# A change to a kernel

A Trainium2 kernel in Tile for eight cores. Each change is traced through the code before it is run; then its result is given, and at the end why.

## The inputs

From the reference program:

~~~python
kernel_name = 'mk_audio_tower_d1_tok_aud1d512_r4_9e9fda'
~~~

The reference program's inputs, by name, type and shape, before any split over the cores:

~~~text
x: bfloat16 [64, 5000]
L0_tok_weight: bfloat16 [16, 5000, 128]
L0_tok_bias: bfloat16 [16, 128]
L0_tok_mask: bfloat16 [5000, 128]
L0_ffn_gate_w: bfloat16 [8, 128]
L0_ffn_gate_b: bfloat16 [8]
L0_ffn_sw1: bfloat16 [2, 512, 128]
L0_ffn_sb1: bfloat16 [2, 512]
L0_ffn_sw2: bfloat16 [2, 128, 512]
L0_ffn_sb2: bfloat16 [2, 128]
L0_ffn_rw1: bfloat16 [8, 512, 128]
L0_ffn_rb1: bfloat16 [8, 512]
L0_ffn_rw2: bfloat16 [8, 128, 512]
L0_ffn_rb2: bfloat16 [8, 128]
~~~

## The kernel

This version passes the check below.

~~~python
import ml_dtypes
import numpy as np
from concourse import bass, mybir
from concourse.masks import make_identity
from concourse.libnrt import PhysicalAddress, get_dma_mask_from_physical, logical_to_physical_core_id
BF = mybir.dt.bfloat16
F32 = mybir.dt.float32
U32 = mybir.dt.uint32
ALU = mybir.AluOpType
ACTF = mybir.ActivationFunctionType
ENG = mybir.EngineType
AX = mybir.AxisListType
GROUPS = [list(range(8))]
NG = 625
PG, JG = 125, 5
PM = 112
BIG = 1e30
SUBS = tuple((e, 1) for e in range(16))
NP = 2
ORDER = {
    13: ((13, (0, 1, 2)),),
    14: ((14, (0, 1, 2)), (13, (3, 4)), (14, (3, 4))),
}
def input_shard_spec():
    g = ("core_a", "core_b", "hbm")
    q = ("core_b", "hbm")
    return {
        "x": (None, g),
        "L0_tok_weight": (None, g, None),
        "L0_tok_mask": (g, None),
        "L0_ffn_rw1": ("core_a", q, None),
        "L0_ffn_rw2": ("core_a", None, q),
        "L0_ffn_sw1": ("core_a", q, None),
        "L0_ffn_sw2": ("core_a", None, q),
        "L0_ffn_rb1": ("core_a", q),
        "L0_ffn_sb1": ("core_a", q),
    }
def _consts():
    a = np.zeros((128, 319), np.float32)
    p = np.arange(128)[:, None]
    q = np.arange(32)[None, :]
    a[:, 0:32] = np.where((p % 32) // 16 == q // 16, 0.0, BIG)
    a[:, 32:160] = np.eye(128) - 1.0 / 128
    b = a[:, 160:]
    for h in range(2):
        for r in range(8):
            for i in range(8):
                b[h * 64 + r * 8 + i, 15 + 2 * h + 16 * i] = 1.0
                b[h * 64 + r * 8 + i, 143 + 2 * i + h] = 1.0
    c = np.zeros((16, 128), np.float32)
    for e in range(16):
        c[e, e:128:16] = 1.0
    return [m.astype(ml_dtypes.bfloat16) for m in (a, c)]
def kernel(tc, ins, outs):
    nc = tc.nc
    out = outs[0]
    x_d, w_d, m_d = ins["x"], ins["L0_tok_weight"], ins["L0_tok_mask"]
    ca_d, cc_d = [nc.inline_tensor(m, name=f"kconst{i}") for i, m in enumerate(_consts())]
    with (
        tc.sbuf_pool(name="sb", bufs=1) as sb,
        tc.psum_pool(name="ps", bufs=1) as ps,
        tc.manual_schedule(engines={ENG.PE, ENG.Activation, ENG.DVE, ENG.SP, ENG.Pool}),
    ):
        def st(shape, dt, name):
            return sb.tile(shape, dt, name=name)
        def pt(shape, dt, name, tag):
            return ps.tile(shape, dt, name=name, tag=tag, bufs=1)
        ca = st([128, 319], BF, "ca")
        cb = ca[:, 160:319]
        cc_ = st([16, 128], BF, "cc_")
        idt = st([128, 128], BF, "idt")
        ident = idt[:]
        bigm = ca[:, 0:32]
        cent = ca[:, 32:160]
        x_s = st([64, NG], BF, "x_s")
        mask = st([PG, JG * 128], BF, "mask")
        wt = st([PG, 16, JG * 128], BF, "wt")
        wm = [st([PG, n, JG * 128], BF, f"wm{i}") for i, (_, n) in enumerate(SUBS)]
        part = [st([64, 256], BF, f"part{i}") for i in range(8)]
        got = [st([128, 256], BF, f"got{i}") for i in range(4)]
        fin = [st([128, 2, 2, 128], BF, f"fin{i}") for i in range(2)]
        zer = st([128, 512], BF, "zer")
        perm = st([128, 128], F32, "perm")
        xT = st([PG, JG, 64], BF, "xT")
        w1n = st([128, 5, 128], BF, "w1n")
        w2n = st([64, 5, 2, 128], BF, "w2n")
        w1c = st([128, 5, 128], BF, "w1c")
        w2a = st([128, 2, 128], BF, "w2a")
        w1a = st([128, 2, 128], BF, "w1a")
        wsh2 = st([128, 1, 2, 128], BF, "wsh2")
        wsh34 = st([128, 2, 2, 128], BF, "wsh34")
        wall = [st([128, 8, 2, 128], BF, f"wall{k}") for k in range(5)]
        tokb = st([16, 128], BF, "tokb")
        b2s = st([128, 128], BF, "b2s")
        gw = st([8, 128], BF, "gw")
        gwc = st([8, 128], BF, "gwc")
        gb = st([8, 1], BF, "gb")
        gwT = st([128, 8], BF, "gwT")
        wT = st([128, 32], BF, "wT")
        tT = st([128, 128], BF, "tT")
        t = st([128, 128], BF, "t")
        eps = st([128, 1], F32, "eps")
        iota = st([128, 8], F32, "iota")
        cwe = st([128, 32], BF, "cwe")
        cT = st([128, 128], BF, "cT")
        nc.vector.memset(zer[:], 0.0)
        make_identity(nc, idt[:])
        nc.vector.memset(eps[:], 1e-5)
        for f in fin:
            nc.vector.memset(f[:], 0.0)
        junk = st([128, 1], F32, "junk")
        nc.scalar.activation(junk[:], eps[:], ACTF.Sqrt)
        wt1 = pt([128, 512], F32, "wps", "W")
        def warm(wps, n, cols=512):
            for _ in range(n):
                nc.tensor.matmul(wps[:, 0:cols], zer[:, 0:128], zer[:, 0:cols], start=True, stop=True)
        with tc.collective(
            replica_groups=GROUPS,
            shared_outs=[g[:] for g in got] + [w[:] for w in wall + fin],
            sems=NP + 6,
        ) as cc:
            nc.sync.dma_start(out=mask[0:PM, :], in_=m_d[0 : PM * JG, :].rearrange("(p j) d -> p (j d)", j=JG))
            nc.scalar.dma_start(out=x_s[:], in_=x_d[:, :])
            nc.sync.dma_start(
                out=wt[PM:PG, :, :], in_=w_d[:, PM * JG : NG, :].rearrange("e (p j) d -> p e (j d)", j=JG)
            )
            nc.scalar.dma_start(
                out=mask[PM:PG, :], in_=m_d[PM * JG : NG, :].rearrange("(p j) d -> p (j d)", j=JG)
            )
            for e0, n in SUBS:
                for c0, c1 in ((0, 384), (384, 640)) if e0 >= 14 else ((0, 640),):
                    nc.sync.dma_start(
                        out=wt[0:PM, e0 : e0 + n, c0:c1],
                        in_=w_d[e0 : e0 + n, 0 : PM * JG, :].rearrange("e (p j) d -> p e (j d)", j=JG)[:, :, c0:c1],
                    )
            nc.sync.dma_start(out=ca[:], in_=ca_d[:, :])
            rw1, sw1 = ins["L0_ffn_rw1"], ins["L0_ffn_sw1"]
            rw2, sw2 = [ins[f"L0_ffn_{n}"].rearrange("e (p h) f -> p e h f", h=2) for n in ("rw2", "sw2")]
            nc.sync.dma_start(out=w1n[:, 0:2, :], in_=rw1[0:2].rearrange("e f d -> f e d"))
            nc.sync.dma_start(out=w2n[:, 0:2, :, :], in_=rw2[:, 0:2])
            nc.sync.dma_start(out=w1n[:, 2:4, :], in_=rw1[2:4].rearrange("e f d -> f e d"))
            nc.sync.dma_start(out=w1n[:, 4:5, :], in_=sw1.rearrange("e f d -> f e d"))
            nc.sync.dma_start(out=w2n[:, 2:4, :, :], in_=rw2[:, 2:4])
            nc.sync.dma_start(out=w2n[:, 4:5, :, :], in_=sw2)
            nc.gpsimd.dma_start(out=tokb[:], in_=ins["L0_tok_bias"][:, :])
            nc.gpsimd.dma_start(out=cc_[:], in_=cc_d[:, :])
            nc.gpsimd.dma_start(out=gw[:], in_=ins["L0_ffn_gate_w"][:, :])
            nc.gpsimd.dma_start(out=gb[:], in_=ins["L0_ffn_gate_b"][:].rearrange("(e a) -> e a", a=1))
            rb1 = ins["L0_ffn_rb1"].rearrange("(a e) f -> a e f", a=1)
            nc.gpsimd.dma_start(out=w1a[127:128, :, :], in_=rb1[:, 0:2, :])
            for w, k in ((wsh2, 2), (wsh34, 3)):
                nc.gpsimd.dma_start(out=w[127:128, 0:1, 0, :], in_=rb1[:, k : k + 1, :])
            nc.gpsimd.dma_start(
                out=wsh34[127:128, 1:2, 0, :], in_=ins["L0_ffn_sb1"].rearrange("(a e) f -> a e f", a=1)
            )
            nc.gpsimd.memset(tT[:], 1.0)
            nc.gpsimd.tensor_copy(
                perm[:].rearrange("k (h i) -> k h i", h=2), idt[:].rearrange("k (i h) -> k h i", h=2)
            )
            nc.gpsimd.memset(cwe[:], 0.0)
            nc.gpsimd.memset(cT[:], 0.0)
            nc.gpsimd.memset(cwe[:, 8:10], 1.0)
            nc.gpsimd.memset(b2s[:], 0.0)
            for g in range(4):
                n = 8 if g else 4
                for e in range(0, 8, n):
                    nc.sync.dma_start(
                        out=b2s[32 * g + e : 32 * g + e + n, :], in_=ins["L0_ffn_rb2"][e : e + n, :]
                    )
                nc.sync.dma_start(out=b2s[32 * g + 8 : 32 * g + 10, :], in_=ins["L0_ffn_sb2"][:, :])
            nc.gpsimd.iota(
                iota[:], pattern=[[1, 8]], base=0, channel_multiplier=0, allow_small_or_imprecise_dtypes=True
            )
            warm(wt1, 7)
            xps = pt([PG, JG, 64], BF, "xps", "A2")
            for j in range(JG):
                nc.tensor.transpose(xps[:, j, :], x_s[:, j : NG : JG], idt[0:64, 0:64])
            nc.scalar.copy(xT[:], xps[:])
            warm(wt1, 4)
            incs = {}
            pos = []
            for i, (e0, n) in enumerate(SUBS):
                for c0, c1 in ((0, 384), (384, 640)) if e0 >= 13 else ((0, 640),):
                    (nc.gpsimd if (e0, c0) == (13, 384) else nc.vector).tensor_tensor(
                        out=wm[i][:, :, c0:c1],
                        in0=wt[:, e0 : e0 + n, c0:c1],
                        in1=mask[:, c0:c1].unsqueeze(1).to_broadcast([PG, n, c1 - c0]),
                        op=ALU.mult,
                    )
                if e0 == 6:
                    h_ps = pt([128, 128], F32, "h_ps", "B")
                    hT_ps = pt([128, 128], F32, "hT_ps", "W")
                    nc.tensor.matmul(h_ps[:], cc_[:], tokb[:], start=True, stop=False)
                    nc.tensor.matmul(hT_ps[:], tokb[:], cc_[:], start=True, stop=True)
                pos.append(pt([64, n * 128], F32, f"po{i}", f"A{i % 3}"))
                for i2, js in ORDER.get(e0, ((i, range(JG)),)):
                    for j in js:
                        nc.tensor.matmul(
                            pos[i2][:], xT[:, j, :], wm[i2][:, :, j * 128 : (j + 1) * 128],
                            start=(j == 0), stop=(j == JG - 1),
                        )
                    if JG - 1 in js:
                        nc.scalar.copy(part[i2 // 2][:, (i2 % 2) * 128 : (i2 % 2) * 128 + 128], pos[i2][:])
                for q in {9: (4, 0, 1, 2, 3), 14: (5, 6), 15: (7,)}.get(e0, ()):
                    gq, hq = q // 2, q % 2
                    incs[q] = cc.remote_dma_broadcast_einops(
                        got[gq][64 * hq : 64 * hq + 64, :], part[q][:],
                        remote_sem=cc.sems[gq // 3], local_sem=cc.sems[NP + 4],
                        rearrange="R (S b) f -> S (R b) f", sizes=dict(S=8, b=8),
                    )
            hT_v = hT_ps[:].rearrange("d (b e) -> d b e", e=16)
            def consume(i):
                if i == 1:
                    cc.wait_inc(cc.sems[0], sum(incs[j] for j in range(6)), acquire=[g[:] for g in got[0:3]])
                elif i == 3:
                    cc.wait_inc(cc.sems[1], incs[6] + incs[7], acquire=[got[3][:]])
                es = [(4 * i + k, got[i][:, k * 128 : (k + 1) * 128]) for k in range(2)]
                for e, g in es:
                    nc.tensor.matmul(h_ps[:], cb[:, 15 - e : 143 - e], g, start=False, stop=(e == 13))
                for e, g in es:
                    nc.tensor.matmul(
                        hT_v[:, :, e : e + 3 : 2], g, cb[:, 143:159].rearrange("p (b h) -> p b h", h=2),
                        start=False, stop=True, skip_group_check=True,
                    )
            nc.vector.tensor_scalar(
                out=gwc[:], in0=gw[:], scalar1=gw[:, 127:128], scalar2=0.5, op0=ALU.subtract, op1=ALU.mult
            )
            nc.vector.tensor_scalar(out=gwc[:, 127:128], in0=gb[:], scalar1=0.5, scalar2=None, op0=ALU.mult)
            consume(1)
            consume(0)
            consume(2)
            for k in range(2):
                nc.vector.tensor_scalar(
                    out=w1c[:, k, :], in0=w1n[:, k, :], scalar1=w1n[:, k, 127:128], scalar2=None, op0=ALU.subtract
                )
            wp1 = pt([128, 2, 128], BF, "wp1", "A1")
            for k in range(2):
                nc.tensor.transpose(wp1[:, k, :], w1c[:, k, :], ident)
            wp2 = pt([128, 2, 128], BF, "wp2", "A2")
            for k in range(2):
                for hf in range(2):
                    nc.tensor.transpose(wp2[:, k, 64 * hf : 64 * hf + 64], w2n[:, k, hf, :], idt[0:64, 0:64])
            def perm2(ap):
                return ap.rearrange("f e (p h) -> f e h p", h=2)
            def unperm2(ap):
                return ap.rearrange("f e (h p) -> f e h p", h=2)
            nc.vector.tensor_copy(w1a[0:127, :, :], wp1[0:127, :, :])
            def share(k, src):
                incs[10 + k] = cc.remote_dma_broadcast_einops(
                    wall[k][:].rearrange("p r a d -> p r (a d)"), src.rearrange("p a d -> p (a d)"),
                    remote_sem=cc.sems[NP + max(k - 2, 0)], local_sem=cc.sems[NP + 4], repeat="R p f -> S p R f",
                )
            def center(k):
                nc.gpsimd.tensor_scalar(
                    out=w1c[:, k, :], in0=w1n[:, k, :], scalar1=w1n[:, k, 127:128], scalar2=None, op0=ALU.subtract
                )
            center(2)
            center(3)
            consume(3)
            gp = pt([128, 8], BF, "gp", "A0")
            nc.tensor.transpose(gp[:], gwc[:], idt[0:8, 0:8])
            bs1 = st([128, 6], F32, "bs1")
            mv1 = st([128, 2], F32, "mv1")
            hT = st([128, 128], BF, "hT")
            nc.scalar.copy(perm2(w2a[:]), unperm2(wp2[:]))
            nc.scalar.copy(hT[:], hT_ps[:])
            share(0, w2a[:])
            share(1, w1a[:])
            center(4)
            nc.vector.bn_stats(out=bs1[:], in_=h_ps[:])
            nc.vector.bn_aggr(out=mv1[:], in_=bs1[:])
            h = st([128, 128], F32, "h")
            nc.scalar.copy(h[:], h_ps[:])
            pq = st([128, 2], F32, "pq")
            nc.scalar.activation(pq[:, 0:1], mv1[:, 1:2], ACTF.Sqrt, bias=1e-5)
            nc.scalar.activation(pq[:, 1:2], mv1[:, 1:2], ACTF.Sqrt, scale=128.0)
            hm = st([128, 128], F32, "hm")
            nc.gpsimd.tensor_scalar(
                out=hm[:], in0=h[:], scalar1=mv1[:, 0:1], scalar2=None, op0=ALU.subtract
            )
            nc.scalar.activation(junk[:], eps[:], ACTF.Exp)
            wt2 = pt([128, 512], F32, "wt2", "W")
            hC_ps = pt([128, 128], F32, "hC_ps", "A1")
            nc.tensor.matmul(hC_ps[:], cent, hT[:], start=True, stop=True)
            warm(wt2, 2)
            hC = st([128, 128], BF, "hC")
            nc.vector.tensor_copy(hC[:], hC_ps[:])
            G = pt([128, 32], F32, "G", "A2")
            for g in range(4):
                sl = slice(32 * g, 32 * g + 32)
                nc.tensor.matmul(G[sl, :], hC[:, sl], hC[:, sl], start=True, stop=True, tile_position=(0, 32 * g))
            wpa = pt([128, 3, 128], BF, "wpa", "A0")
            wpb = pt([128, 3, 128], BF, "wpb", "B")
            for k in range(3):
                for hf in range(2):
                    nc.tensor.transpose(
                        wpb[:, k, 64 * hf : 64 * hf + 64], w2n[:, k + 2, hf, :], idt[0:64, 0:64]
                    )
            for k in range(3):
                nc.tensor.transpose(wpa[:, k, :], w1c[:, k + 2, :], ident)
            warm(wt2, 1)
            nc.scalar.copy(perm2(wsh2[:, :, 1, :]), unperm2(wpb[:, 0:1, :]))
            nc.vector.scalar_tensor_tensor(
                out=pq[:, 1:2], in0=pq[:, 0:1], scalar=1e-12, in1=pq[:, 1:2], op0=ALU.mult, op1=ALU.add
            )
            nc.vector.tensor_copy(gwT[:], gp[:])
            rq = st([128, 2], F32, "rq")
            nc.vector.reciprocal(out=rq[:], in_=pq[:])
            rrow = st([128, 32], F32, "rrow")
            nc.vector.transpose(out=rrow[:], in_=rq[:, 1:2].to_broadcast([128, 32]))
            P = st([128, 32], F32, "P")
            nc.vector.scalar_tensor_tensor(
                out=P[:], in0=G[:], scalar=rq[:, 1:2], in1=rrow[:], op0=ALU.mult, op1=ALU.mult
            )
            S = st([128, 32], F32, "S")
            nc.vector.scalar_tensor_tensor(
                out=S[:], in0=P[:], scalar=-1.0, in1=P[:], op0=ALU.mult, op1=ALU.mult
            )
            nc.tensor.matmul(wt2[0:32, 0:32], S[:], S[:], start=True, stop=True)
            warm(wt2, 1)
            warm(wt2, 1, 256)
            ns = st([128, 32], F32, "ns")
            nmx = st([128, 1], F32, "nmx")
            nc.vector.tensor_tensor_reduce(
                out=ns[:], in0=bigm, in1=S[:], scale=1.0, scalar=3e38, op0=ALU.add, op1=ALU.min,
                accum_out=nmx[:],
            )
            ew = st([128, 32], BF, "ew")
            rs = st([128, 1], F32, "rs")
            nc.scalar.activation(ew[:], ns[:], ACTF.Exp, bias=nmx[:], scale=-1.0)
            xl = st([128, 128], BF, "xl")
            nc.vector.tensor_scalar(
                out=xl[:], in0=hm[:], scalar1=rq[:, 0:1], scalar2=None, op0=ALU.mult
            )
            nc.vector.tensor_copy(wsh34[0:127, :, 0, :], wpa[0:127, 1:3, :])
            nc.vector.transpose(out=wT[:], in_=ew[:])
            nc.vector.reduce_sum(out=rs[:], in_=ew[:], axis=AX.X)
            nc.vector.tensor_copy(wsh2[0:127, 0, 0, :], wpa[0:127, 0, :])
            rr = st([128, 1], F32, "rr")
            hce = st([128, 129], F32, "hce")
            hc = hce[:, 0:128]
            nc.vector.tensor_scalar(
                out=hce[:, 128:129], in0=rs[:], scalar1=float(np.sqrt(128e-5)), scalar2=None, op0=ALU.mult
            )
            c_ps = pt([128, 128], F32, "c_ps", "A1")
            for g in range(4):
                sl = slice(32 * g, 32 * g + 32)
                nc.tensor.matmul(
                    c_ps[sl, :], wT[sl, :], xl[sl, :], start=True, stop=True, tile_position=(32 * g, 32 * g)
                )
            warm(wt2, 2)
            share(2, wsh2[:, 0, :, :])
            nc.vector.scalar_tensor_tensor(
                out=hc, in0=hm[:], scalar=rs[:], in1=c_ps[:], op0=ALU.mult, op1=ALU.add
            )
            sq = st([128, 129], F32, "sq")
            ssq = st([128, 1], F32, "ssq")
            nc.vector.tensor_tensor_reduce(
                out=sq[:], in0=hce[:], in1=hce[:], scale=1.0, scalar=0.0, op0=ALU.mult, op1=ALU.add,
                accum_out=ssq[:],
            )
            warm(wt2, 3)
            nc.vector.tensor_copy(perm2(wsh34[:, :, 1, :]), unperm2(wpb[:, 1:3, :]))
            for k in range(3, 5):
                share(k, wsh34[:, k - 3, :, :])
            sd = st([128, 1], F32, "sd")
            nc.scalar.activation(sd[:], ssq[:], ACTF.Sqrt, scale=1.0 / 128)
            r2 = st([128, 1], F32, "r2")
            nc.vector.reciprocal(out=r2[:], in_=sd[:])
            nc.vector.reciprocal(out=rr[:], in_=rs[:])
            nc.vector.tensor_scalar(out=t[:], in0=hc, scalar1=r2[:], scalar2=None, op0=ALU.mult)
            h2 = st([128, 128], F32, "h2")
            nc.vector.scalar_tensor_tensor(
                out=h2[:], in0=c_ps[:], scalar=rr[:], in1=h[:], op0=ALU.mult, op1=ALU.add
            )
            tT_ps = pt([128, 128], BF, "tT_ps", "W")
            nc.tensor.transpose(tT_ps[:], t[:], ident)
            oh = pt([128, 128], F32, "oh", "A2")
            nc.tensor.matmul(oh[:], perm[:], h2[:], start=True, stop=True)
            nc.vector.tensor_copy(
                tT[0:127, :].rearrange("d (h p) -> d h p", h=2),
                tT_ps[0:127, :].rearrange("d (p h) -> d h p", h=2),
            )
            lg_ps = pt([128, 8], F32, "lg_ps", "B")
            top = st([128, 8], F32, "top")
            idx = st([128, 8], U32, "idx")
            idf = st([128, 2], F32, "idf")
            th = st([128, 8], F32, "th")
            sel0 = st([128, 8], F32, "sel0")
            sel1 = st([128, 8], F32, "sel1")
            d1 = st([128, 8], F32, "d1")
            pe = st([128, 8], F32, "pe")
            se = st([128, 1], F32, "se")
            cw = st([128, 8], F32, "cw")
            def gate_a():
                nc.vector.max(out=top[:], in_=lg_ps[:])
            def gate_b():
                nc.vector.tensor_scalar(out=d1[:], in0=th[:], scalar1=1.0, scalar2=None, op0=ALU.add)
                nc.vector.max_index(out=idx[:], in_max=top[:], in_values=lg_ps[:])
                nc.vector.tensor_copy(idf[:], idx[:, 0:2])
                nc.vector.tensor_scalar(
                    out=sel0[:], in0=iota[:], scalar1=idf[:, 0:1], scalar2=None, op0=ALU.is_equal
                )
                nc.vector.tensor_scalar(
                    out=sel1[:], in0=iota[:], scalar1=idf[:, 1:2], scalar2=None, op0=ALU.is_equal
                )
                nc.vector.reciprocal(out=d1[:], in_=d1[:])
                nc.vector.tensor_tensor(out=sel0[:], in0=sel0[:], in1=sel1[:], op=ALU.add)
                nc.vector.tensor_scalar(
                    out=pe[:], in0=d1[:], scalar1=-0.5, scalar2=None, op0=ALU.add, op1=ALU.add, accum_out=se[:]
                )
                nc.vector.reciprocal(out=se[:], in_=se[:])
                for dst in (cwe[:, 0:8], cw[:]):
                    nc.vector.scalar_tensor_tensor(
                        out=dst, in0=pe[:], scalar=se[:], in1=sel0[:], op0=ALU.mult, op1=ALU.mult
                    )
            acc = [st([128, 128], F32, f"acc{a}") for a in range(2)]
            res = st([128, 128], BF, "res")
            hgs = {}
            def W1(k, r):
                return wall[1][:, r, k, :] if k < 2 else wall[k][:, r, 0, :]
            def W2(k, r):
                return wall[0][:, r, k, :] if k < 2 else wall[k][:, r, 1, :]
            def mm1(k):
                if k == 0:
                    cc.wait_inc(cc.sems[NP], sum(incs[10 + j] for j in range(3)), acquire=[w[:] for w in wall[0:3]])
                if k > 2:
                    cc.wait_inc(cc.sems[NP + k - 2], incs[10 + k], acquire=[wall[k][:]])
                cuts = {0: (0, 2, 8), 3: (0, 4, 8), 4: (0, 5, 7, 8)}.get(k, (0, 8))
                if k == 0:
                    hps = [pt([128, 2, 128], F32, "hp00", "W"), pt([128, 6, 128], F32, "hp01", "A0")]
                else:
                    hps = [pt([128, 8, 128], F32, f"hp{k}", f"A{k % 3}")]
                def hp(r0, r1):
                    if k == 0 and r0 >= 2:
                        return hps[1][:, r0 - 2 : r1 - 2, :]
                    return hps[0][:, r0:r1, :]
                for r in range(8):
                    if (k, r) == (0, 2):
                        nc.tensor.matmul(lg_ps[:], tT[:], gwT[:], start=True, stop=True)
                        gate_a()
                    nc.tensor.matmul(hp(r, r + 1)[:, 0, :], W1(k, r), tT[:], start=True, stop=True)
                for r0, r1 in zip(cuts, cuts[1:]):
                    hg = st([128, r1 - r0, 128], BF, f"hg{k}{r0}")
                    nc.scalar.activation(hg[:], hp(r0, r1), ACTF.Gelu)
                    for r in range(r0, r1):
                        hgs[k, r] = hg[:, r - r0, :]
                    if (k, r0) == (0, 0):
                        nc.scalar.activation(th[:], lg_ps[:], ACTF.Tanh, bias=top[:, 0:1], scale=-1.0)
            os_ = {}
            def mm2(k, pe_only=False, dve_only=False):
                if k < 4:
                    if not dve_only:
                        if k >= 2:
                            os_[k] = [
                                pt([128, 128], F32, f"o{k}{a}", tag)[:]
                                for a, tag in enumerate(("B", "A2") if k == 2 else ("W", "A0"))
                            ]
                        else:
                            o = pt([128, 2, 128], F32, f"o{k}", "BW"[k % 2])
                            os_[k] = [o[:, a, :] for a in range(2)]
                        for a in range(2):
                            for c in range(4):
                                nc.tensor.matmul(
                                    os_[k][a], hgs[k, 4 * a + c], W2(k, 4 * a + c),
                                    start=(c == 0), stop=(c == 3),
                                )
                    if pe_only:
                        return
                    o = os_[k]
                    for a in range(2):
                        e = 4 * a + k
                        if (k, a) == (0, 1):
                            nc.vector.tensor_scalar(
                                out=acc[1][:], in0=o[a], scalar1=cw[:, e : e + 1], scalar2=None, op0=ALU.mult
                            )
                        else:
                            dst = acc[a]
                            nc.vector.scalar_tensor_tensor(
                                out=dst[:], in0=o[a], scalar=cw[:, e : e + 1], in1=dst[:],
                                op0=ALU.mult, op1=ALU.add,
                            )
                    if k == 3:
                        nc.vector.tensor_tensor(out=acc[0][:], in0=acc[0][:], in1=acc[1][:], op=ALU.add)
                else:
                    for r in range(8):
                        nc.tensor.matmul(osh[:], hgs[k, r], W2(k, r), start=False, stop=(r == 7))
                    nc.vector.tensor_tensor(out=res[:], in0=osh[:], in1=acc[0][:], op=ALU.add)
            mm1(0)
            nc.vector.tensor_copy(acc[0][:], oh[:])
            mm1(1)
            mm1(2)
            gate_b()
            for g in range(4):
                sl = slice(32 * g, 32 * g + 32)
                nc.vector.transpose(out=cT[sl, sl], in_=cwe[sl, :])
            mm2(0, pe_only=True)
            mm1(3)
            mm2(0, dve_only=True)
            mm2(1)
            mm1(4)
            mm2(2)
            mm2(3)
            osh = pt([128, 128], F32, "osh", "B")
            nc.tensor.matmul(osh[:], cT[:], b2s[:], start=True, stop=False)
            mm2(4)
            cc.wait_inc(
                cc.sems[NP + 4], len(incs) * nc.gpsimd.remote_dma_broadcast_local_sem_inc,
                acquire_for_writing=[p[:] for p in part] + [w2a[:], w1a[:], wsh2[:], wsh34[:]],
                block_collective=True,
            )
            for arm in tc.SwitchCoreId([ENG.Pool], n=256):
                rank = arm.logical % 8
                node = arm.node_id_4
                if True:
                    dst = PhysicalAddress.from_phys(
                        logical_to_physical_core_id(arm.logical - rank, node), node_id=node
                    )
                    mask_ = get_dma_mask_from_physical(arm.pa.phys, dst.phys)
                    half = rank // 4
                    p0 = 64 * (rank % 2)
                    pieces = [
                        (
                            [bass.Src(res[64 * hf : 64 * hf + 64, :])],
                            [
                                bass.Dst(
                                    fin[half][p0 : p0 + 64, rank // 2 % 2, hf, :],
                                    rid=dst.rid, pnc=dst.pnc, write_sem=cc.sems[NP + (3, 5)[half]].sem,
                                )
                            ],
                        )
                        for hf in range(2)
                    ]
                    cc.remote_dma_fused([bass.RemoteDMATransfer(dma_engine_mask=mask_, pieces=pieces)])
                if not rank:
                    for i in range(2):
                        tot = 0
                        for r in range(4 * i, 4 * i + 4):
                            src = logical_to_physical_core_id(arm.logical + r, node)
                            tot += bin(get_dma_mask_from_physical(src, arm.pa.phys)).count("1")
                        cc.wait_inc(cc.sems[NP + (3, 5)[i]], tot, acquire=[fin[i][:]])
        o_v = out[:, :, :].flatten().rearrange("(i s q f) -> i q s f", i=2, s=2, q=128)
        for i in range(2):
            nc.sync.dma_start(out=o_v[i], in_=fin[i][:].rearrange("q s h d -> q s (h d)"))
~~~

## The check

Each version is built for the chip and then run in the instruction-level simulator with its race detector on. The run must end, and the outputs must be finite and agree with the reference within bounds. A version can fail by a data race, a semaphore race, a deadlock, NaN or inf, wrong values, a read of memory that it has not written, or a refusal by the build. The simulator fills memory that was never written with NaN and refuses most reads of bytes that still belong to an earlier tile. Tile gives a tile its slot at its first write; tiles of one tag take their slots in the order in which the code first writes them, while other ready work may be reordered; a deadlock over slots is found when the kernel is built.

## Change 1, to the kernel above

~~~diff
--- before.py
+++ after.py
@@ -250,12 +250,12 @@
                     wall[k][:].rearrange("p r a d -> p r (a d)"), src.rearrange("p a d -> p (a d)"),
                     remote_sem=cc.sems[NP + max(k - 2, 0)], local_sem=cc.sems[NP + 4], repeat="R p f -> S p R f",
                 )
-            def center(k):
-                nc.gpsimd.tensor_scalar(
+            def center(k, eng):
+                eng.tensor_scalar(
                     out=w1c[:, k, :], in0=w1n[:, k, :], scalar1=w1n[:, k, 127:128], scalar2=None, op0=ALU.subtract
                 )
-            center(2)
-            center(3)
+            center(2, nc.gpsimd)
+            center(3, nc.gpsimd)
             consume(3)
             gp = pt([128, 8], BF, "gp", "A0")
             nc.tensor.transpose(gp[:], gwc[:], idt[0:8, 0:8])
@@ -266,18 +266,14 @@
             nc.scalar.copy(hT[:], hT_ps[:])
             share(0, w2a[:])
             share(1, w1a[:])
-            center(4)
             nc.vector.bn_stats(out=bs1[:], in_=h_ps[:])
             nc.vector.bn_aggr(out=mv1[:], in_=bs1[:])
+            center(4, nc.vector)
             h = st([128, 128], F32, "h")
             nc.scalar.copy(h[:], h_ps[:])
             pq = st([128, 2], F32, "pq")
             nc.scalar.activation(pq[:, 0:1], mv1[:, 1:2], ACTF.Sqrt, bias=1e-5)
             nc.scalar.activation(pq[:, 1:2], mv1[:, 1:2], ACTF.Sqrt, scale=128.0)
-            hm = st([128, 128], F32, "hm")
-            nc.gpsimd.tensor_scalar(
-                out=hm[:], in0=h[:], scalar1=mv1[:, 0:1], scalar2=None, op0=ALU.subtract
-            )
             nc.scalar.activation(junk[:], eps[:], ACTF.Exp)
             wt2 = pt([128, 512], F32, "wt2", "W")
             hC_ps = pt([128, 128], F32, "hC_ps", "A1")
@@ -289,6 +285,12 @@
             for g in range(4):
                 sl = slice(32 * g, 32 * g + 32)
                 nc.tensor.matmul(G[sl, :], hC[:, sl], hC[:, sl], start=True, stop=True, tile_position=(0, 32 * g))
+            Gs = st([128, 32], F32, "Gs")
+            nc.gpsimd.tensor_copy(Gs[:], G[:])
+            hm = st([128, 128], F32, "hm")
+            nc.gpsimd.tensor_scalar(
+                out=hm[:], in0=h[:], scalar1=mv1[:, 0:1], scalar2=None, op0=ALU.subtract
+            )
             wpa = pt([128, 3, 128], BF, "wpa", "A0")
             wpb = pt([128, 3, 128], BF, "wpb", "B")
             for k in range(3):
@@ -310,7 +312,7 @@
             nc.vector.transpose(out=rrow[:], in_=rq[:, 1:2].to_broadcast([128, 32]))
             P = st([128, 32], F32, "P")
             nc.vector.scalar_tensor_tensor(
-                out=P[:], in0=G[:], scalar=rq[:, 1:2], in1=rrow[:], op0=ALU.mult, op1=ALU.mult
+                out=P[:], in0=Gs[:], scalar=rq[:, 1:2], in1=rrow[:], op0=ALU.mult, op1=ALU.mult
             )
             S = st([128, 32], F32, "S")
             nc.vector.scalar_tensor_tensor(
~~~

### Trace

1. The diff, hunk by hunk.
 - `center(k)` becomes `center(k, eng)`; calls for k = 2 and 3 pass `nc.gpsimd`. Buffers `w1n`, `w1c`, both SBUF.
 - `center(4)` on Pool, placed before `bn_stats`, becomes `center(4, nc.vector)` after `bn_aggr`. Buffers `w1n[:, 4, :]`, `w1c[:, 4, :]`.
 - The `hm` tile and its Pool `tensor_scalar` leave their place before the `Exp` warm-up activation.
 - After the four `G` matmuls: a new SBUF tile `Gs` [128, 32] F32, `nc.gpsimd.tensor_copy(Gs[:], G[:])`, then the `hm` tile and its Pool `tensor_scalar`. `G` is PSUM, tag "A2".
 - `P`'s `in0` changes from `G[:]` to `Gs[:]`.

2. `center(2)` and `center(3)`. The helper body is `eng.tensor_scalar(out=w1c[:, k, :], in0=w1n[:, k, :], scalar1=w1n[:, k, 127:128], ..., op0=ALU.subtract)`. With `eng` bound to `nc.gpsimd` these are the same two instructions at the same queue position. Shapes are [128, 128] BF with a [128, 1] scalar. Nothing changes.

3. `center(4, nc.vector)`. Is the operand set legal on the Vector engine? The earlier loop `for k in range(2): nc.vector.tensor_scalar(out=w1c[:, k, :], ...)` has the same form, all in SBUF and starting at partition 0. Does anyone need `w1c[:, 4, :]` before it is written? The only reader is `nc.tensor.transpose(wpa[:, k, :], w1c[:, k + 2, :], ident)` at k = 2, which comes later in program order. The source `w1n[:, 4:5, :]` is loaded by `nc.sync.dma_start(out=w1n[:, 4:5, :], in_=sw1...)` well before. Could the new place on the Vector queue close a cycle of waits? In front of it stand `bn_stats` and `bn_aggr`, which need `h_ps` complete; the next Vector work is `nc.vector.tensor_copy(hC[:], hC_ps[:])`. `center(4)` depends on a load only, so it waits for nothing later in the stream. This one closes on the order of writer and reader.

4. `hm`'s new place. Its inputs are `h` (written by `nc.scalar.copy(h[:], h_ps[:])`) and `mv1[:, 0:1]` (written by `bn_aggr`), both issued earlier. Its readers are `nc.vector.tensor_scalar(out=xl[:], in0=hm[:], ...)` and `nc.vector.scalar_tensor_tensor(out=hc, in0=hm[:], ...)`, both later. The name `hm` is defined before both. On Pool, what is now in front of it is the copy of `G`, so `hm` waits for the four `G` matmuls. Those wait for `hC`, which comes from `hC_ps`, which comes from `cent` and `hT`; none of them reads `hm`. No cycle arises on this account.

5. Pool neighbours of the added copy. Before it come `center(2)`, `center(3)`, `share(0, ...)` and `share(1, ...)`; after it `hm`, then `share(2, wsh2[:, 0, :, :])`. `share(2)` needs `wsh2`, written by Scalar and Vector from `wpb` and `wpa`. The copy would precede these, and the chain behind `G` does not need `share(2)`. Queue order alone gives no hang.

6. Space for `Gs`. It takes 32 × 4 = 128 bytes per partition, a small growth. The PSUM tags do not change: `G` stays in "A2", and the next "A2" tile in the code is `oh`. The slot's release now hangs on the Pool read of `G` in place of the Vector read in `P`. `oh`'s matmul needs `h2`, far downstream, so the release would come in time.

7. `P` with `in0=Gs[:]`. `Gs` is F32 [128, 32] and so is `rrow`; the scalar is `rq[:, 1:2]`. All three lie in SBUF and start at partition 0, so the start quadrants agree. Who writes `Gs`? Only the new Pool copy, over all 128 partitions and 32 columns. The four matmuls write `G[sl, :]` for sl = 0:32, 32:64, 64:96 and 96:128, each with 32 columns, so the whole source is covered. Dtype and values would be preserved, since fp32 is copied to fp32.

8. Is the copy itself legal? `G = pt([128, 32], F32, "G", "A2")`, and `pt` allocates with `ps.tile(...)` from `tc.psum_pool(name="ps", bufs=1)`. So `G[:]` is a PSUM access pattern. The engine is named outright: `nc.gpsimd.tensor_copy`. It is not `nc.any`, so nothing may route it elsewhere, and Pool is among the engines listed in `tc.manual_schedule(engines={...})`. The Trainium skill's PSUM page states that GpSimd has no PSUM read or write port, and that any GpSimd op with a PSUM operand fails the verifier in the compiler back end with "GPSIMD Instructions cannot access PSUM". Step 6's release by a Pool read therefore needs correcting: that read is not one the hardware has.

9. Does any other Pool instruction in the file touch PSUM, which would show such an access passing? The compute lines written on `nc.gpsimd` are the memsets of `tT`, `cwe`, `cT` and `b2s`; the copy of `idt` into `perm`; the `iota`; the `tensor_tensor` for (13, 384) on `wt` and `mask`; the centres; and `hm` from `h`. Each operand comes from `st`, hence SBUF. The earlier `hm` reads `h`, an SBUF copy that Scalar made of `h_ps`, and not `h_ps`. No passing line gives Pool a PSUM operand, so the new copy is the first.

10. Weighing. The moves of `center(4)` and `hm` hold on dependencies, and `Gs` is fully written before `P` as far as bytes go. The one fault is `nc.gpsimd.tensor_copy(Gs[:], G[:])`, whose source is in PSUM. It depends on no schedule or data: operand memory and engine are both fixed when the kernel is built, so the refusal should come before any simulation. Wrong values or a race would need the instruction to be accepted first. The forecast is a refusal by the build on that line.

Verdict before the run: the build refuses it (chance of passing: 3 in 100).

### Result

The version was refused by the build.

~~~text
ValueError: I-458 (InstTensorCopy): ins[0], tensor 'G_452', is in PSUM, which the Pool engine (nc.gpsimd) cannot read or write, and the compiler refuses it. Issue this instruction on nc.vector or nc.scalar, or give it a tensor in SBUF
~~~

## Why change 1 failed

Another version passed the same check. Against the failing version (the hunks that bear on the fault; 3 others are left out):

~~~diff
--- before.py
+++ after.py
@@ -285,12 +290,6 @@
             for g in range(4):
                 sl = slice(32 * g, 32 * g + 32)
                 nc.tensor.matmul(G[sl, :], hC[:, sl], hC[:, sl], start=True, stop=True, tile_position=(0, 32 * g))
-            Gs = st([128, 32], F32, "Gs")
-            nc.gpsimd.tensor_copy(Gs[:], G[:])
-            hm = st([128, 128], F32, "hm")
-            nc.gpsimd.tensor_scalar(
-                out=hm[:], in0=h[:], scalar1=mv1[:, 0:1], scalar2=None, op0=ALU.subtract
-            )
             wpa = pt([128, 3, 128], BF, "wpa", "A0")
             wpb = pt([128, 3, 128], BF, "wpb", "B")
             for k in range(3):
@@ -312,7 +308,7 @@
             nc.vector.transpose(out=rrow[:], in_=rq[:, 1:2].to_broadcast([128, 32]))
             P = st([128, 32], F32, "P")
             nc.vector.scalar_tensor_tensor(
-                out=P[:], in0=Gs[:], scalar=rq[:, 1:2], in1=rrow[:], op0=ALU.mult, op1=ALU.mult
+                out=P[:], in0=G[:], scalar=rq[:, 1:2], in1=rrow[:], op0=ALU.mult, op1=ALU.mult
             )
             S = st([128, 32], F32, "S")
             nc.vector.scalar_tensor_tensor(
~~~

The failing version adds `nc.gpsimd.tensor_copy(Gs[:], G[:])`. `G` is made by `pt([128, 32], F32, "G", "A2")`, and `pt` allocates from `tc.psum_pool(name="ps", bufs=1)`, so the copy's only input lies in PSUM while its engine is fixed as Pool. The message says this: I-458, an InstTensorCopy, has `ins[0]`, tensor 'G_452', in PSUM, "which the Pool engine (nc.gpsimd) cannot read or write".

The rule is in the message and in the Trainium skill's PSUM page: GpSimd has no PSUM read or write port. Engine and operand memory are both fixed as the kernel is built, so the ValueError depends on no schedule, value or semaphore.

The repair deletes `Gs` and its copy, and lets `P` read `in0=G[:]` on `nc.vector`, which the same page allows to read PSUM. That instruction has one PSUM tensor input; `rrow` and the scalar `rq[:, 1:2]` are in SBUF. This is a cure: no Pool instruction has a PSUM operand any more. The kernel before the change held to the same rule, reading `G[:]` on Vector and giving Pool's `hm` the SBUF copy `h`, made by `nc.scalar.copy(h[:], h_ps[:])`.

On a chip. The build refuses this version, so no program exists and nothing reaches a chip.

The trace in hindsight. Step 8 decided it: it took `G` back to `ps.tile(...)`, found the engine named outright, and applied the PSUM rule that the message repeats. Step 9 supports it: every Pool compute operand it lists comes from `st`. Step 6 spoke of a Pool read of `G` that would release the "A2" slot; step 8 withdrew that itself. The result settles the legality of the copy only. The moves of `center(4)` to Vector and of `hm` behind the copy, argued in steps 3 to 5, are not run in this version, since the build stopped at the copy. The printed hunks of the passing version take `hm` out of its new place, and do not show where `center(4)` stands.

To carry over. When a change moves a copy or evacuation onto `nc.gpsimd`, trace each operand to the pool that allocated it: an operand from a PSUM pool is refused, however sound its order and shapes are.
